# A change to a kernel

A Trainium2 kernel in raw Bass. Each change is traced through the code before it is run; then its result is given, and at the end why.

## The inputs

The reference program's inputs, by name, type and shape:

~~~text
x: float32 [12500, 128]
src: int32 [412500]
dst: int32 [412500]
edge_attr_32: float32 [412500, 32]
edge_weight: float32 [412500]
L0_gnn_w_in: float32 [128, 64]
L0_gnn_b_in: float32 [64]
L0_gnn_w_f1: float32 [32, 64]
L0_gnn_b_f1: float32 [64]
L0_gnn_w_f2: float32 [64, 64]
L0_gnn_b_f2: float32 [64]
L0_gnn_w_o1: float32 [64, 128]
L0_gnn_b_o1: float32 [128]
L0_gnn_w_o2: float32 [128, 128]
L0_gnn_b_o2: float32 [128]
L1_gnn_W: float32 [128, 128]
L1_gnn_b: float32 [128]
L1_gnn_gamma: float32 [128]
L1_gnn_beta: float32 [128]
~~~

## The kernel

This version passes the check below. Parts that the changes do not touch are left out, as marked.

~~~python
from contextlib import ExitStack
import concourse.bass as bass
from concourse import mybir
F32 = mybir.dt.float32
BF16 = mybir.dt.bfloat16
I32 = mybir.dt.int32
U32 = mybir.dt.uint32
F16 = mybir.dt.float16
ALU = mybir.AluOpType
ACT = mybir.ActivationFunctionType
AX = mybir.AxisListType
P = 128
N, E = 12500, 412500
D, F, R = 128, 64, 32
J = 8
# ... lines 16 to 48 left out
NBK = HI
BT = 36
# ... lines 51 to 56 left out
SEG = (13, 8)
# ... lines 58 to 64 left out
HA, HB = 13, 8
HG = 32
# ... lines 67 to 70 left out
def free(g):
    return g + 1
# ... lines 73 to 109 left out
class Memory:
    def __init__(self, nc, ctx):
# ... lines 112 to 138 left out
        self.ps = ctx.enter_context(nc.psum_tensor("ps", [P, 8, 512], F32))
# ... lines 140 to 144 left out
        self.hi16 = self.big[:, 22128:23792].bitcast(BF16)
        self.hb16 = self.big[:, 23792:25456].bitcast(BF16)
        self.work = self.big[:, 16128:16128 + WORK]
# ... lines 148 to 169 left out
        self.iota_w = view(P, P)
# ... lines 171 to 195 left out
def zero_table(eng, table, width, zeros, done):
    flat = table.rearrange("(p r) d -> p (r d)", p=P)
    per = NT * width // P // 3
    for t in range(3):
        n = per // ZERO_COLS
        eng.dma_start(flat[:, t * per:(t + 1) * per].rearrange("p (n c) -> p n c", n=n),
                      zeros[:, :].unsqueeze(1).to_broadcast([P, n, ZERO_COLS])).then_inc(done, 16)
# ... lines 203 to 210 left out
def setup_stages(nc, m, io):
    ps, work = m.ps, m.work
# ... lines 213 to 232 left out
    hot = m.arena[:, 8192:8192 + (HA + HB) * HG * J // 2].bitcast(BF16)
    hot_a = hot[:, 0:HA * HG * J].rearrange("p (g a j) -> p g a j", a=HA, j=J)
    hot_b = hot[:, HA * HG * J:].rearrange("p (g b j) -> p g b j", b=HB, j=J)
# ... lines 236 to 268 left out
    with ExitStack() as ctx:
# ... lines 270 to 318 left out
        def _(act):
# ... lines 320 to 329 left out
            act.dma_start(m.bin_s.rearrange("o (t d) -> o t d", t=B),
                          io["b_in"].rearrange("(o i d) -> o i d", o=1, i=1).to_broadcast([1, B, F])).then_inc(s_w, 16)
            act.dma_start(b2_f, io["b_f2"].rearrange("(o d) -> o d", o=1).to_broadcast([3, F])).then_inc(s_b2in, 16)
            act.dma_start(m.bo1_s[:, :], io["b_o1"].rearrange("(p o) -> p o", o=1)).then_inc(s_w, 16)
            act.dma_start(m.bo2_s[:, :], io["b_o2"].rearrange("(o d) -> o d", o=1).to_broadcast([NP, D])).then_inc(s_w, 16)
# ... lines 335 to 342 left out
            def stage(before, here, after):
                if here and not (isinstance(here[0], int) and here[0] + 2 >= NB):
# ... lines 345 to 377 left out
        def _(pool):
# ... lines 379 to 385 left out
            nc.gpsimd.iota(m.iota_w[:, :], [[1, P]], base=0, channel_multiplier=0,
# ... lines 387 to 415 left out
        def _(pe):
# ... lines 417 to 433 left out
            for c in range(GC):
                t = pe.matmul(psM[:, c * P:(c + 1) * P], lim[:, c:c + 1].to_broadcast([P, P]), m.ident[:, :],
# ... lines 436 to 445 left out
            def count_digits(k):
                pe.wait_ge(s_hot, ready(k, 0))
                for g in range(HG):
                    mm = pe.matmul(psB, hot[:, HA * J * g:HA * J * (g + 1)], hot[:, HA * HG * J + HB * J * g:HA * HG * J + HB * J * (g + 1)], start=False, stop=False,
# ... lines 450 to 481 left out
        def _(dve):
# ... lines 483 to 510 left out
            nc.vector.tensor_reduce(tile_min, v, AX.X, ALU.min).then_inc(s_tile, 1)
            nc.vector.tensor_reduce(tile_max, v, AX.X, ALU.max).then_inc(s_tile, 1)
            nc.vector.tensor_copy(mid, fg["dst"].rearrange("p (n e) -> p n e", e=CHUNK)[:, :, CHUNK // 2]).then_inc(s_tile, 1)
            dve.wait_ge(s_tile, 3)
            nc.vector.tensor_reduce(lim[:, 0:GC], tile_min.rearrange("p (c t) -> p c t", c=GC), AX.X, ALU.min).then_inc(s_lim, 1)
            nc.vector.tensor_reduce(lim[:, GC:2 * GC], tile_max.rearrange("p (c t) -> p c t", c=GC), AX.X,
                                    ALU.max).then_inc(s_lim, 1)
            for edge, off in zip((tile_min, tile_max), tile_off):
                nc.vector.tensor_tensor(off.rearrange("p (k t) -> p k t", t=TILES), edge.rearrange("p (k t) -> p k t", t=TILES),
                                        mid.unsqueeze(2).to_broadcast([P, 8, TILES]), ALU.subtract).then_inc(s_tile, 1)
# ... lines 521 to 523 left out
            for t, (w, n) in enumerate(FIRST):
                nc.vector.tensor_scalar(strays[:, 0, t, :], tile_off[0].rearrange("p (k t) -> p t k", t=TILES)[:, t, :],
                                        float(w), float(NT), ALU.is_lt, ALU.mult)
                last = nc.vector.tensor_scalar(strays[:, 1, t, :], tile_off[1].rearrange("p (k t) -> p t k", t=TILES)[:, t, :],
                                               float(w + n - 1), float(NT), ALU.is_gt, ALU.mult)
# ... lines 529 to 534 left out
            nc.vector.tensor_reduce(widest, spans, AX.X, ALU.max).then_inc(s_lim, 1)
# ... lines 536 to 543 left out
            nc.vector.tensor_copy(m.hi16, hi_int).then_inc(s_dig, 1)
# ... lines 545 to 553 left out
            nc.vector.tensor_scalar(m.stat, m.hi16, float(BROWS), None, ALU.mult).then_inc(s_dig, 1)
            dve.wait_ge(s_own, 5)
            nc.vector.tensor_scalar(own, m.iota_w[:, 0:J], pid[:, 1:2], None, ALU.is_equal)
            nc.vector.tensor_scalar(fold_up, m.iota_w[:, 0:HA], pid[:, 2:3], None, ALU.is_equal).then_inc(s_own, 1)
            nc.vector.tensor_scalar(pid[:, 3:4], pid[:, 2:3], 1.0, None, ALU.subtract).then_inc(s_own, 1)
            dve.wait_ge(s_own, 7)
            nc.vector.scalar_tensor_tensor(fold, m.iota_w[:, 0:HA], pid[:, 3:4], fold_up, ALU.is_equal,
                                           ALU.subtract).then_inc(s_fold, 1)
            nc.vector.tensor_scalar(inner, pid[0:HA, 0:1], float(HA - 1), None, ALU.is_lt)
            nc.vector.tensor_scalar(extra, pid[0:HA, 0:1], float(HA - 1), float(HPADS), ALU.is_ge, ALU.mult).then_inc(s_fold, 1)
            dve.wait_ge(s_dig, 6)
            def count_buckets(t):
                nc.vector.tensor_tensor(diag, psB.rearrange("p (b j) -> p b j", b=HB),
                                        own[0:HA * J, :].unsqueeze(1).to_broadcast([HA * J, HB, J]), ALU.mult).then_inc(s_count, 1)
                dve.wait_ge(s_count, 2 * t + 1)
                nc.vector.tensor_reduce(per_b[:, HB * t:HB * t + HB], diag, AX.X, ALU.add).then_inc(s_count, 1)
            def digit_hots(k):
# ... lines 571 to 577 left out
                for a in range(HA):
                    nc.vector.tensor_scalar(hot_a[:, :, a, :], m.hi16[:, cols].rearrange("p (g j) -> p g j", j=J), float(HB * a), None, ALU.is_ge)
# ... lines 580 to 582 left out
            hi_of = m.hi16.rearrange("p (g j) -> p g j", j=J)
            rank_of = m.stat.rearrange("p (g j) -> p g j", j=J)
            half = GPAD // 2
            def mark_twins(n):
                d, part = n % (J - 1) + 1, slice(half * (n // (J - 1)), half * (n // (J - 1)) + half)
                same = twins[:, 0:half * (J - d)].rearrange("p (g j) -> p g j", g=half)
                dve.wait_ge(s_twin, 2 * n)
                nc.vector.tensor_tensor(same, hi_of[:, part, d:J], hi_of[:, part, 0:J - d], ALU.is_equal).then_inc(s_twin, 1)
                dve.wait_ge(s_twin, 2 * n + 1)
                nc.vector.tensor_tensor(rank_of[:, part, d:J], rank_of[:, part, d:J], same, ALU.add).then_inc(s_twin, 1)
# ... lines 593 to 616 left out
            nc.vector.tensor_scalar(b2_row, b2_high, m.ident[0:3, 0:1], None, ALU.mult).then_inc(s_b2, 1)
# ... lines 618 to 621 left out
            nc.vector.scalar_tensor_tensor(b2_row, b2_mid, m.ident[0:3, 1:2], b2_row, ALU.mult, ALU.add).then_inc(s_b2, 1)
            dve.wait_ge(s_b2, 6)
            for j in range(J):
                nc.vector.scalar_tensor_tensor(m.b2_s[:, F * j:F * j + F], b2_low, m.ident[0:3, 2:3], b2_row,
                                               ALU.mult, ALU.add).then_inc(s_b2, 1)
# ... lines 627 to 632 left out
            lead = start[:, :, 0].unsqueeze(2).to_broadcast([1, NBT, GB])
# ... lines 634 to 638 left out
            nc.vector.tensor_scalar(bounds[:, 0:DENSE], bounds[:, 0:DENSE], 0.0, float(NT), ALU.is_lt, ALU.mult).then_inc(s_bound, 1)
            dve.wait_ge(s_bound, 3)
            nc.vector.tensor_reduce(limits[:, 0:1], bounds, AX.X, ALU.max)
            nc.vector.tensor_reduce(limits[:, 1:2], psS[0:1, 0:P], AX.X, ALU.max).then_inc(s_bound, 1)
# ... lines 643 to 646 left out
            nc.vector.tensor_scalar(cnt, psN, -1.0, None, ALU.mult).then_inc(s_broken, 1)
# ... lines 648 to 656 left out
            nc.vector.tensor_scalar(short, short, inner, None, ALU.mult).then_inc(s_broken, 1)
            dve.wait_ge(s_broken, 8)
            nc.vector.tensor_reduce(worst, broken, AX.X, ALU.max).then_inc(s_broken, 1)
            dve.wait_ge(s_folded, 2)
            nc.vector.tensor_scalar(limits[:, 2:3], psV, float(NT), None, ALU.mult).then_inc(s_bound, 1)
            dve.wait_ge(s_bound, 5)
            dve.wait_ge(s_split, 2 * NB + 2)
            nc.vector.tensor_scalar(m.negwin[:, :], m.base_bc[:, :], work[:, 5950:5951], -1.0, ALU.add, ALU.mult).then_inc(s_bc, 1)
            nc.vector.tensor_reduce(flag_f, limits, AX.X, ALU.max).then_inc(s_fl, 1)
# ... lines 666 to 670 left out
        for t in range(3):
            body(3 * i + t, t, i)
    for b in range(NBK - NBK % 3, NBK):
        body(b, b % 3, b // 3)
def bucket_rows(b):
    return BT if isinstance(b, int) and b == NBK - 1 else REST
def slot_of(part, here):
    return (here[1] - SEG_FROM[part[0]]) % 2
def staged_parts(eng, n, stage):
    def near(g):
        return [(k, k % 2, k // 2) if 0 <= k < n else None for k in (g - 1, g, g + 1)]
    def part(g):
        for phase, at in enumerate(SEG_FROM):
            if at <= g <= at + NBK - 1:
                return phase, g - at
        return None
    def loop(a, z):
        with eng.Fori(0, (z - a) // 2) as i:
            for c in (a, a + 1):
                at = part(a)
                stage(*[(2 * i + k, k % 2, i + k // 2) for k in (c - 1, c, c + 1)],
                      (at[0], 2 * i + c - SEG_FROM[at[0]]) if at else None)
    def alone(g):
        stage(*near(g), part(g))
    alone(-1)
    alone(0)
    loop(1, SEG_FROM[0])
    alone(SEG_FROM[0])
    loop(SEG_FROM[0] + 1, SEG_FROM[0] + NBK - 1)
    alone(SEG_FROM[0] + NBK - 1)
    alone(SEG_FROM[1])
    loop(SEG_FROM[1] + 1, SEG_FROM[1] + NBK - 1)
    alone(SEG_FROM[1] + NBK - 1)
    loop(SEG_FROM[1] + NBK, n - 2)
    for g in (n - 2, n - 1, n):
        alone(g)
def filter_layer(nc, m, io):
    sems = filter_stages(nc, m, io)
    nc.clear_and_free_semaphores(sems)
    nc.all_engine_barrier()
def filter_stages(nc, m, io):
    ps, work = m.ps, m.work
    def slots(at, width, n=2):
        return [work[:, at + width * s:at + width * s + width] for s in range(n)]
    attr = slots(0, J * R)
    weight = slots(512, J)
    hwin = [v.bitcast(BF16) for v in slots(528, 3 * F // 2)]
    drow = [v[0:2, :].bitcast(BF16) for v in slots(720, GE // 2)]
    attrT = work[:, 1744:2000]
    log1p = work[:, 2000:2512]
    relu = work[:, 2512:3024]
    hid = slots(3024, 512)
    pick = [v.bitcast(BF16) for v in slots(4048, J * P // 2)]
    weighed = work[:, 5072:5584]
    hot = work[:, 5584:5584 + NBK * J // 2].bitcast(BF16).rearrange("p (h j) -> p h j", j=J)
    msg = work[:, 7664:8176]
# ... lines 727 to 734 stand in the diff
    count = slots(11576, 1)
    degrow = m.arena[0:1, :]
    seg = [m.xs_wide[:, SEG[0] * MROW // 2 * t:SEG[0] * MROW // 2 * (t + 1)].bitcast(BF16).rearrange("p (r c) -> p r c", c=MROW)
           for t in range(2)]
    seg_hot = m.xs_wide[:, 2522:2522 + P * SEG[0] // 2].bitcast(BF16)
    seg_low = m.xs_wide[:, 3354:3362].bitcast(BF16)
    seg_small = m.xs_wide[:, 3362:3362 + F]
    seg_agg = [m.xs_wide[:, 3426 + F * t:3426 + F * t + F] for t in range(2)]
    node_early = m.xs_wide[:, 3554:3554 + P * BT // 2].bitcast(BF16).rearrange("p (n r) -> p n r", r=BT)
    bucket = [m.arena[:, BT * MROW // 2 * t:BT * MROW // 2 * (t + 1)].bitcast(BF16).rearrange("p (r c) -> p r c", c=MROW)
              for t in range(3)]
    node_hot = [v.bitcast(BF16) for v in slots(0, P * BT // 2, 3)]
    node_of = work[:, 6912:9216].bitcast(BF16).rearrange("p (n r) -> p n r", r=BT)
    low_bits = [v.bitcast(BF16) for v in slots(9216, BT // 2, 3)]
    sums = slots(9280, 3 * F, 3)
    small = slots(9856, F, 3)
    agg = slots(10048, F, 3)
    before_rest = slots(10240, 2 * F, 3)
    first_parts = slots(10624, F, 3)
    e_attr, e_weight = attr, weight
    e_srow = [v[0:2, :].bitcast(BF16) for v in slots(544, GE // 2)]
    e_attrT = work[:, 2832:3088]
    e_log1p = work[:, 3088:3600]
    e_relu = work[:, 3600:4112]
    e_hid = slots(4112, 512)
    gidx = [v.bitcast(U32) for v in slots(11788, J)]
    grow = slots(5136, J * F)
    one_lo = work[:, 6160:6672].bitcast(BF16)
    one_hi = work[:, 6672:6672 + 396].bitcast(BF16)
    same = [v.bitcast(BF16) for v in slots(7136, J * P // 2)]
    e_weighed = work[:, 8160:8672]
    e_msg = work[:, 8672:9184]
    parts = [v.bitcast(BF16) for v in slots(9184, 3 * J * F // 2)]
    summed = slots(10720, J * F)
    e_sidx = [v.bitcast(U32) for v in slots(11744, J)]
    earlier = slots(11760, J)
    first = work[:, 11776:11776 + J]
    dst_i = work[:, 2592:2592 + J].bitcast(I32)
    lo_i = work[:, 2600:2600 + J].bitcast(I32)
    hi_i = work[:, 2608:2608 + J].bitcast(I32)
    lo_f = work[:, 2616:2616 + J]
    hi_f = work[:, 2624:2624 + J]
    NHI = NT // P
    deg_hl = work[0:NHI, 8160:8160 + P]
    tabs = work[0:NP, 0:K * B * F].rearrange("p (k n) -> p k n", k=K)
    half_sum = [work[0:NP, 1024 + 256 * t:1280 + 256 * t] for t in range(3)]
    ps_deg = ps[0:1, 0, 0:P]
    ps_seg = ps[:, 0, P:P + 3 * F]
    ps_hid = ps[:, 1, :]
    ps_filt = ps[:, 2, :]
# ... lines 785 to 790 stand in the diff
    e_ps_sum = ps[:, 4, :]
    e_ps_src = ps[:, 5:7, :].rearrange("p a b -> p (a b)")
    e_ps_dst = ps[:, 7, :]
    sems = []
    with ExitStack() as ctx:
        def sem(name):
            sems.append(nc.alloc_semaphore(name="filter_" + name))
            return sems[-1]
        edges_in = [sem("edges_loaded0"), sem("edges_loaded1")]
        window_in = [sem("window_loaded0"), sem("window_loaded1")]
        gathered = [sem("rows_gathered0"), sem("rows_gathered1")]
        scattered = m.scattered
        attr_turned, attr_copied, hid_made, ln_made, hid_done = (
            sem("attr_turned"), sem("attr_copied"), sem("hid_made"), sem("ln_made"), sem("hid_done"))
        act_steps, window_turn = sem("act_steps"), sem("window_turn")
        src_out, dst_out, same_done, far_done, pick_done = (
            sem("src_broadcast"), sem("dst_broadcast"), sem("same_done"), sem("far_done"), sem("pick_done"))
        filt_made, row_picked, weighed_done, msg_done = (
            sem("filter_made"), sem("rows_picked"), sem("weighed_done"), sem("msg_done"))
        high_done, rest_done, mid_done, low_done = sem("high_done"), sem("rest_done"), sem("mid_done"), sem("low_done")
        sum_made, sum_copied, first_done, idx_done = (
            sem("sum_made"), sem("sum_copied"), sem("first_done"), sem("idx_done"))
        hot_done, prefix_made, rank_mul, rank_done, total_made = (
            sem("rank_hots"), sem("prefix_made"), sem("rank_products"), sem("rank_done"), sem("total_made"))
        hots_added, holes_put, deg_zeroed = sem("rank_hots_added"), sem("holes_put"), sem("deg_zeroed")
        deg_turned, deg_added, gidx_done, pool_turn = (
            sem("deg_turned"), sem("deg_added"), sem("gidx_done"), sem("pool_turn"))
        digits, onehots, deg_counted, deg_stored = (
            sem("dst_digits"), sem("onehots_done"), sem("deg_counted"), sem("deg_stored"))
        deg_final, tables_put, srcT_done = sem("deg_final"), sem("tables_put"), sem("srcT_done")
        bucket_in = [sem(f"bucket_loaded{t}") for t in range(3)]
        parts_in, parts_out = [sem(f"parts_loaded{t}") for t in range(3)], [sem("parts_stored0"), sem("parts_stored1")]
        seg_in = [sem("segment_loaded0"), sem("segment_loaded1")]
        seg_seen = sem("segment_seen")
        seg_lows, seg_hots, seg_summed, seg_halves, seg_folded = (
            sem("segment_lows"), sem("segment_hots"), sem("segment_summed"), sem("segment_halves"), sem("segment_folded"))
        x_back, parts_added = sem("x_loaded_again"), sem("parts_added")
        agg_out = [sem(f"agg_stored{t}") for t in range(3)]
        low_put, nodes_hot, bucket_summed, sums_out, halves, agg_done = (
            sem("low_bits"), sem("node_hots"), sem("bucket_summed"), sem("sums_copied"), sem("agg_halves"), sem("agg_done"))
        tabs_in, added_up, agg_put = sem("tables_in"), sem("tables_summed"), sem("agg_put")
        block = ctx.enter_context(nc.Block())
        def load_attr(sp, g, s, last):
            at = E - GE if last else g * GE
            sp.dma_start(attr[s], io["edge_attr"][bass.ds(at, GE), :].rearrange("(p j) r -> p (j r)", p=P)).then_inc(edges_in[s], 16)
        def load_weight(sp, g, s, last):
            at = E - GE if last else g * GE
            sp.dma_start(weight[s], io["edge_weight"][bass.ds(at, GE)].rearrange("(p j) -> p j", p=P)).then_inc(window_in[s], 16)
        def sync_windows(sp):
            def load_edges(g, s, last=False):
                load_attr(sp, g, s, last)
                sp.dma_start(drow[s], m.dst_hl[bass.ds(g, 1), :, :].rearrange("o t e -> (o t) e")).then_inc(edges_in[s], 16)
            def load_window(g, s, last=False):
                load_weight(sp, g, s, last)
                base = sp.value_load(m.base_i[0:1, bass.ds(g, 1)], min_val=0, max_val=N)
                sp.dma_start(hwin[s], m.h_parts[bass.ds(base, P), :]).then_inc(window_in[s], 16)
            def turn(k, s):
# ... lines 848 to 858 left out
            sp.dma_start(degrow.rearrange("o (n c) -> o n c", c=ZERO_COLS),
                         m.zeros[0:1, :].unsqueeze(1).to_broadcast([1, NT // ZERO_COLS, ZERO_COLS])).then_inc(deg_zeroed, 16)
# ... lines 861 to 865 left out
            def load_seg(phase, k, s):
                q = (NBK - 1) * phase + k
                if phase == 1 and isinstance(k, int) and k == 0:
                    sp.wait_ge(seg_summed, NBK)
                if not isinstance(k, int) or k >= 2:
# ... lines 871 to 923 left out
            def load_bucket(b, t):
                if isinstance(b, int) and b == NBK - 1:
# ... lines 926 to 936 left out
            def turn(b, t, i):
                if not isinstance(b, int):
# ... lines 939 to 942 left out
                if not isinstance(b, int):
# ... lines 944 to 1007 left out
        def pe_windows(pe):
# ... lines 1009 to 1022 left out
                pe.wait_ge(ln_made, free(g))
                for q in range(4):
                    mm = pe.matmul(ps_hid[:, P * q:P * q + P], m.w1_s[:, q % 2, :], attrT[:, P * (q // 2):P * (q // 2) + P],
                                   start=True, stop=True)
                mm.then_inc(hid_made, 1)
            def rows(g, s, turn):
                pe.wait_ge(window_in[s], 32 * (turn + 1))
                pe.wait_ge(pick_done, ready(g, 0))
                pe.wait_ge(msg_done, free(g))
                for j in range(J):
                    for n in range(3):
                        mm = pe.matmul(ps_row[:, F * j:F * j + F], pick[s][:, P * j:P * j + P], hwin[s][:, F * n:F * n + F],
                                       start=(n == 0), stop=(n == 2))
                mm.then_inc(row_picked, 1)
            def filters(g, s):
                pe.wait_ge(hid_done, ready(g, 1))
                pe.wait_ge(weighed_done, free(g))
                pe.matmul(ps_filt, m.ones3[:, :], m.b2_s[:, :], start=True, stop=False, skip_group_check=True)
                for q in range(J // 2):
                    mm = pe.matmul(ps_filt[:, P * q:P * q + P], hid[s][:, P * q:P * q + P], m.w2_s[:, :],
                                   start=False, stop=(q == J // 2 - 1), skip_group_check=True)
                mm.then_inc(filt_made, 1)
            def prefix(g):
                pe.wait_ge(hots_added, ready(g, 0))
                pe.matmul(ps_rank, lower, tile_hot, start=False, stop=False, skip_group_check=True).then_inc(prefix_made, 1)
            def degrees(g, s):
                pe.wait_ge(deg_added, free(g))
                pe.matmul(ps_deg, count[s], m.ident[:, :], start=True, stop=True).then_inc(deg_turned, 1)
            def totals(g):
                pe.wait_ge(rank_mul, ready(g, 0))
                pe.matmul(ps_rank, m.below[:, :], tile_hot, start=False, stop=False, skip_group_check=True).then_inc(total_made, 1)
            def sum_seg(phase, k, s):
                q = (NBK - 1) * phase + k
                n = SEG[phase]
                pe.wait_ge(seg_hots, q + 2)
                pe.wait_ge(seg_folded, q + 1)
                hots = seg_hot[:, 0:P * n].rearrange("p (n r) -> p n r", r=n)
                for r in range(n):
                    mm = pe.matmul(ps_seg, hots[:, :, r], seg[s][:, r, 0:3 * F], start=(r == 0), stop=(r == n - 1))
                mm.then_inc(seg_summed, 1)
            def stage(before, here, after, part):
                if part and not (isinstance(part[1], int) and part[1] == 0):
                    sum_seg(part[0], part[1] - 1, slot_of(part, here) ^ 1)
                if after:
                    turn_attr(*after)
                    spread_dst(*after[:2])
                    hidden(after[0])
                if here:
                    prefix(here[0])
                    rows(*here)
                    filters(*here[:2])
                    degrees(*here[:2])
                    totals(here[0])
            pe.sem_inc(row_picked, 2)
            pe.sem_inc(filt_made, 2)
            pe.sem_inc(hid_made, 1)
# ... lines 1079 to 1086 stand in the diff
                pe.wait_ge(nodes_hot, b + 4)
                pe.wait_ge(sums_out, b + 1)
                n = bucket_rows(b)
                hots = node_hot[t][:, 0:P * n].rearrange("p (n r) -> p n r", r=n)
                for r in range(n):
                    mm = pe.matmul(ps_bucket[t], hots[:, :, r], bucket[t][:, r, 0:3 * F], start=(r == 0), stop=(r == n - 1))
                mm.then_inc(bucket_summed, 1)
            thirds(pe, add_bucket)
        def pe_general(pe):
            def hidden(g, s, turn):
                pe.wait_ge(edges_in[s], 32 * (turn + 1))
                pe.wait_ge(ln_made, free(g))
                for q in range(2):
                    t = pe.transpose(e_ps_attr[:, P * q:P * q + P], e_attr[s][:, P * q:P * q + P], m.ident[:, :])
                t.then_inc(attr_turned, 1)
                pe.wait_ge(attr_copied, ready(g, 1))
                for q in range(4):
                    mm = pe.matmul(ps_hid[:, P * q:P * q + P], m.w1_s[:, q % 2, :], e_attrT[:, P * (q // 2):P * (q // 2) + P],
                                   start=True, stop=True)
                mm.then_inc(hid_made, 1)
            def spread_src(g, s):
                pe.wait_ge(same_done, free(g))
                for q in range(2):
                    mm = pe.matmul(e_ps_src[:, 512 * q:512 * q + 512], m.split[:, :], e_srow[s][:, 512 * q:512 * q + 512],
                                   start=True, stop=True)
                mm.then_inc(src_out, 1)
            def filters(g, s):
                pe.wait_ge(hid_done, ready(g, 1))
                pe.wait_ge(weighed_done, free(g))
                pe.matmul(ps_filt, m.ones3[:, :], m.b2_s[:, :], start=True, stop=False, skip_group_check=True)
                for q in range(J // 2):
                    mm = pe.matmul(ps_filt[:, P * q:P * q + P], e_hid[s][:, P * q:P * q + P], m.w2_s[:, :],
                                   start=False, stop=(q == J // 2 - 1), skip_group_check=True)
                mm.then_inc(filt_made, 1)
            def degrees(g, s, turn):
                pe.wait_ge(window_in[s], 16 * (turn + 1))
                pe.wait_ge(onehots, ready(g, 0))
                for j in range(J):
                    mm = pe.matmul(e_ps_dst[0:NHI, 0:P], one_hi.rearrange("p (j h) -> p j h", j=J)[:, j, :],
                                   one_lo[:, P * j:P * j + P], start=False, stop=False, skip_group_check=True)
                mm.then_inc(deg_counted, 1)
            def add_rows(g, s):
                pe.wait_ge(same_done, ready(g, 1))
                pe.wait_ge(low_done, ready(g, 1))
                pe.wait_ge(sum_copied, free(g))
                for j in range(J):
                    for n in range(3):
                        at = J * F * n + F * j
                        mm = pe.matmul(e_ps_sum[:, F * j:F * j + F], same[s][:, P * j:P * j + P], parts[s][:, at:at + F],
                                       start=(n == 0), stop=(n == 2))
                mm.then_inc(sum_made, 1)
            def stage(before, here, after):
                if after:
                    hidden(*after)
                if here:
                    degrees(*here)
# ... lines 1143 to 1173 left out
        def act_windows(act):
# ... lines 1175 to 1208 left out
            act.wait_ge(tables_put, 6)
            for a, z in ((0, WIDE), (WIDE, NP)):
                act.dma_start(m.xs_flat[a:z, 0:X_USED], io["x"].rearrange("(p c) d -> p (c d)", p=NP)[a:z, 0:X_USED]).then_inc(x_back, 16)
            def copy_sums(b, t, i):
                act.wait_ge(bucket_summed, b + 4)
                act.wait_ge(agg_done, b + 1)
                nc.scalar.copy(sums[t], ps_bucket[t]).then_inc(sums_out, 1)
            thirds(act, copy_sums)
            act.wait_ge(x_back, 32)
        def act_general(act):
            act.sem_inc(attr_copied, 1)
            act.sem_inc(ln_made, 1)
            act.sem_inc(sum_copied, 1)
            def stage(before, here, after):
                if after:
                    g = after[0]
                    act.wait_ge(attr_turned, ready(g, 0))
                    act.wait_ge(hid_made, free(g))
                    nc.scalar.copy(e_attrT, e_ps_attr).then_inc(attr_copied, 1)
                if before:
                    g, s, _ = before
                    act.wait_ge(msg_done, ready(g, 1))
                    act.wait_ge(sum_made, free(g))
                    nc.scalar.copy(parts[s][:, 0:J * F], e_msg).then_inc(high_done, 1)
                if after:
                    act_log1p(act, after[0], e_log1p, e_relu, 0)
                if before:
                    g, s, _ = before
                    act.wait_ge(rest_done, ready(g, 0))
                    nc.scalar.copy(parts[s][:, J * F:2 * J * F], e_msg).then_inc(mid_done, 1)
                if after:
                    act_log1p(act, after[0], e_log1p, e_relu, 1)
                if before:
                    g, s, _ = before
                    act.wait_ge(sum_made, ready(g, 2))
                    for k in range(K):
                        act.wait_ge(m.agg_added[k], 32 * g + ZEROED - 32)
                    nc.scalar.copy(summed[s], e_ps_sum).then_inc(sum_copied, 1)
            for k in range(K):
                act.wait_ge(m.agg_added[k], ZEROED)
            staged(act, G, stage)
        @block.scalar
        def _(act):
            act.preload_act_table_set("natural_log_exp_and_others")
            flag = act.value_load(m.flag_i[0:1, 0:1], min_val=0, max_val=1)
            with act.If(flag == 1):
                act_windows(act)
            with act.Else():
                act_general(act)
            act.wait_ge(attr_copied, G)
        def dve_hidden(dve, g, hid, relu, log1p):
            dve.wait_ge(ln_made, ready(g, 1))
            dve.wait_ge(filt_made, free(g))
            nc.vector.tensor_tensor(hid, relu, log1p, ALU.add).then_inc(hid_done, 1)
        def dve_weigh(dve, g, s, weighed):
            dve.wait_ge(filt_made, ready(g, 2))
            nc.vector.tensor_tensor(weighed.rearrange("p (j f) -> p j f", j=J), ps_filt.rearrange("p (j f) -> p j f", j=J),
# ... lines 1266 to 1272 stand in the diff
            dve.sem_inc(nodes_hot, 3)
            dve.sem_inc(deg_added, 1)
            dve.wait_ge(tables_put, 4)
            dve.wait_ge(deg_zeroed, 16)
            def message(g, s):
                dve_weigh(dve, g, s, weighed)
# ... lines 1279 to 1295 stand in the diff
                                        row[s][:, :, 0:F], ALU.subtract).then_inc(rest_done, 1)
            def low(g, s):
                nc.vector.scalar_tensor_tensor(row[s][:, :, 3 * F], m.hi16[:, bass.ds(g * J, J)], -float(P),
                                               m.srcF[:, bass.ds(g * J, J)], ALU.mult, ALU.add)
                dve.wait_ge(mid_done, ready(g, 0))
                nc.vector.tensor_tensor(row[s][:, :, 2 * F:3 * F], msg.rearrange("p (j f) -> p j f", j=J), row[s][:, :, F:2 * F],
                                        ALU.subtract).then_inc(low_done, 1)
            def places(g, s):
                dve.wait_ge(rank_done, ready(g, 0))
                nc.vector.tensor_tensor(sidx[s], rank[s], m.stat[:, bass.ds(g * J, J)], ALU.add).then_inc(idx_done, 1)
            def degrees(g):
                base = dve.value_load(m.base_i[0:1, bass.ds(g, 1)], min_val=0, max_val=N)
                dve.wait_ge(deg_turned, ready(g, 2))
                here = degrow[:, bass.ds(base, P)]
                nc.vector.tensor_tensor(here, here, ps_deg, ALU.add).then_inc(deg_added, 1)
                dve.wait_ge(deg_added, ready(g, 1))
            def fold_seg(phase, k, s):
                q = (NBK - 1) * phase + k
                dve.wait_ge(seg_summed, q + 2)
                dve.sem_inc(seg_seen, 1)
                nc.vector.tensor_copy(seg_small, ps_seg[:, 2 * F:3 * F]).then_inc(seg_halves, 1)
                dve.wait_ge(seg_halves, 2 * q + 1)
                nc.vector.tensor_tensor(seg_small, seg_small, ps_seg[:, F:2 * F], ALU.add).then_inc(seg_halves, 1)
                dve.wait_ge(seg_halves, 2 * q + 2)
                dve.wait_ge(parts_out[s], part_stores(phase, s, k))
                nc.vector.tensor_tensor(seg_agg[s], seg_small, ps_seg[:, 0:F], ALU.add).then_inc(seg_folded, 1)
            def hot_seg(phase, k, s):
                q = (NBK - 1) * phase + k
                n = SEG[phase]
                dve.wait_ge(seg_in[s], seg_loads(phase, s, k))
                dve.wait_ge(seg_hots, q + 1)
# ... lines 1327 to 1333 stand in the diff
            def part_stores(phase, s, k):
                return 16 * (((NBK - s) // 2) * phase + 1) + 8 * (k - s)
            def stage(before, here, after, part):
# ... lines 1337 to 1343 stand in the diff
                    degrees(before[0])
                    rest(*before[:2])
                if here:
                    ranks(*here[:2])
                if before:
                    low(*before[:2])
# ... lines 1350 to 1357 stand in the diff
            dve.sem_inc(seg_hots, 1)
            nc.vector.tensor_copy(node_early, m.iota_w[:, :].unsqueeze(2).to_broadcast([P, P, BT])).then_inc(tables_put, 1)
            dve.wait_ge(tables_put, 5)
            staged_parts(dve, G, stage)
            dve.sem_inc(deg_final, 1)
            dve.wait_ge(total_made, free(G))
            dve.wait_ge(bucket_in[0], 16)
            nc.vector.tensor_copy(node_of, node_early).then_inc(tables_put, 1)
            dve.wait_ge(tables_put, 6)
            def hot_nodes(b, t, i):
                dve.wait_ge(bucket_in[t], 16 * i + 16)
                dve.wait_ge(nodes_hot, b + 1)
                n = bucket_rows(b)
                nc.vector.tensor_copy(low_bits[t][:, 0:n], bucket[t][:, 0:n, 3 * F]).then_inc(low_put, 1)
                dve.wait_ge(low_put, b + 1)
                dve.wait_ge(bucket_summed, b + 1)
                nc.vector.tensor_tensor(node_hot[t][:, 0:P * n].rearrange("p (n r) -> p n r", r=n), node_of[:, :, 0:n],
                                        low_bits[t][:, 0:n].unsqueeze(1).to_broadcast([P, P, n]), ALU.is_equal).then_inc(nodes_hot, 1)
            thirds(dve, hot_nodes)
        def dve_general(dve):
            nc.vector.tensor_scalar(m.srcT[:, :], m.srcF[:, :], m.trash[:, 0:1], None, ALU.subtract).then_inc(srcT_done, 1)
            dve.wait_ge(srcT_done, 1)
            dve.sem_inc(same_done, 1)
            def hots(g, s):
                nc.vector.tensor_copy(dst_i, m.dstF[:, bass.ds(g * J, J)]).then_inc(digits, 1)
                dve.wait_ge(digits, 5 * g + 1)
                nc.vector.tensor_scalar(hi_i, dst_i, 7, None, ALU.logical_shift_right).then_inc(digits, 1)
                nc.vector.tensor_scalar(lo_i, dst_i, P - 1, None, ALU.bitwise_and).then_inc(digits, 1)
                dve.wait_ge(digits, 5 * g + 3)
                nc.vector.tensor_copy(hi_f, hi_i).then_inc(digits, 1)
                nc.vector.tensor_copy(lo_f, lo_i).then_inc(digits, 1)
                dve.wait_ge(digits, 5 * g + 5)
                dve.wait_ge(deg_counted, free(g))
                for one, width, at in ((one_lo, P, lo_f), (one_hi, NHI, hi_f)):
                    last = nc.vector.tensor_tensor(one.rearrange("p (j h) -> p j h", j=J),
                                                   m.iota_w[:, 0:width].unsqueeze(1).to_broadcast([P, J, width]),
                                                   at.unsqueeze(2).to_broadcast([P, J, width]), ALU.is_equal)
                last.then_inc(onehots, 1)
            def indices(g, s):
                if not isinstance(g, int):
                    dve.wait_ge(msg_done, g)
                nc.vector.tensor_copy(gidx[s], m.dstF[:, bass.ds(g * J, J)]).then_inc(gidx_done, 1)
            def matches(g, s, turn, tiles):
                if 0 in tiles:
                    dve.wait_ge(src_out, ready(g, 0))
                    dve.wait_ge(sum_made, free(g))
                for j in tiles:
                    mm = nc.vector.scalar_tensor_tensor(same[s][:, P * j:P * j + P], e_ps_src.rearrange("p (j e) -> p j e", j=J)[:, j, :],
                                                        m.srcF[:, bass.ds(g * J + j, 1)], m.below[:, :], ALU.is_equal, ALU.mult,
                                                        accum_out=earlier[s][:, j:j + 1])
                if J - 1 in tiles:
                    mm.then_inc(same_done, 1)
            def places(g, s):
                dve.wait_ge(same_done, ready(g, 1))
                nc.vector.scalar_tensor_tensor(first, earlier[s], 1.0, m.srcT[:, bass.ds(g * J, J)], ALU.is_equal,
                                               ALU.mult).then_inc(first_done, 1)
# ... lines 1414 to 1417 left out
            def message(g, s, turn):
# ... lines 1419 to 1421 left out
                nc.vector.tensor_tensor(e_msg, grow[s], e_weighed, ALU.mult).then_inc(msg_done, 1)
# ... lines 1423 to 1501 left out
        def pool_general(pool):
            for k in range(K):
                zero_table(pool, m.agg_tab[k], F, m.zeros, m.agg_added[k])
            def gather(g, s, turn):
                pool.wait_ge(gidx_done, ready(g, 0))
                if not isinstance(g, int):
# ... lines 1508 to 1579 left out
def norm_rows(nc, dve, m, norm, q, s, out):
    dve.wait_ge(norm.rooted, 2 * q + 2)
    for t in range(B):
        last = nc.vector.tensor_scalar(out[:, D * t:D * t + D], xs_row(m, q, t), norm.pair[s][:, t, 0:1],
                                       norm.rstd[s][:, t:t + 1], ALU.subtract, ALU.mult)
    last.then_inc(norm.normed, 1)
def norm_shift(nc, dve, norm, q, s):
    dve.wait_ge(norm.rooted, 2 * q + 2)
    nc.vector.scalar_tensor_tensor(norm.shift[s], norm.pair[s][:, :, 0], -1.0, norm.rstd[s], ALU.mult,
                                   ALU.mult).then_inc(norm.shifted, 1)
# ... lines 1590 to 1595 left out
def node_update(nc, m, io):
    ps, work = m.ps, m.work
# ... lines 1598 to 1612 left out
    with ExitStack() as ctx:
# ... lines 1614 to 1630 left out
        def _(sp):
# ... lines 1632 to 1648 left out
            def stage(at):
                if at[3] and not (isinstance(at[3][0], int) and at[3][0] < 2):
# ... lines 1651 to 1664 left out
        def _(pool):
            pool.sem_inc(y_low, 1)
            def add_bias(g):
                rows_here = m.xs[:, bass.ds(g * B, B), :]
                nc.gpsimd.tensor_tensor(rows_here, rows_here, m.bo2_s[:, :].unsqueeze(1).to_broadcast([NP, B, D]),
# ... lines 1670 to 1746 left out
        def _(act):
# ... lines 1748 to 1759 left out
            def copy_agg(g):
                act.wait_ge(agg_turned, ready(g, 2))
                if not isinstance(g, int) or g:
                    act.wait_ge(hid_made, g)
                nc.scalar.copy(aggT, ps_a).then_inc(agg_copied, 1)
            def copy_x(g):
                act.wait_ge(x_turned, ready(g, 2))
                if not isinstance(g, int) or g:
# ... lines 1768 to 1855 left out
def graph_layer(nc, m, io):
    ps, work = m.ps, m.work
# ... lines 1858 to 1865 left out
    earlier = slots(7270, J)
# ... lines 1867 to 1879 left out
    with ExitStack() as ctx:
# ... lines 1881 to 2027 left out
        def dense_hots(dve):
# ... lines 2029 to 2081 left out
            for t in range(4):
                wide = min(P, 448 - P * t)
                nc.vector.tensor_scalar(m.iota_half[:, P * t:P * t + wide], m.iota_w[:, 0:wide], float(P * t), None,
# ... lines 2085 to 2087 left out
            nc.vector.tensor_tensor(mine, mine, m.base_bc[:, DENSE:G].unsqueeze(2).to_broadcast([P, NPG, J]),
                                    ALU.subtract).then_inc(placed, 1)
            nc.vector.tensor_scalar(m.six, m.trash[0:CB, 0:1], float(TRASH), -float(SLOTS), ALU.subtract,
                                    ALU.mult).then_inc(sel_done, 1)
            dve.wait_ge(sel_done, 1)
            nc.vector.tensor_scalar(m.sel_t, m.iota_w[0:CB, :], m.six, None, ALU.add).then_inc(sel_done, 1)
# ... lines 2094 to 2096 left out
            nc.vector.scalar_tensor_tensor(m.sel, m.sel_t, float(SLOTS - 1), m.sel, ALU.is_le, ALU.mult).then_inc(sel_done, 1)
# ... lines 2098 to 2114 left out
            nc.vector.tensor_scalar(code, hi, float(HALF), float(SHIFT), ALU.is_ge, ALU.mult).then_inc(digits, 1)
            nc.vector.tensor_tensor(d4, d4, m.mid.unsqueeze(2).to_broadcast([P, 4, CHUNK]), ALU.subtract).then_inc(digits, 1)
# ... lines 2117 to 2119 left out
            nc.vector.scalar_tensor_tensor(code, dst, float(HALF), code, ALU.mult, ALU.add).then_inc(digits, 1)
# ... lines 2121 to 2267 left out
        def same_rows(dve, g, s):
            dve.wait_ge(dst_out, ready(g, 0))
            dve.wait_ge(sum_made, free(g))
            for j in range(J):
                mm = nc.vector.scalar_tensor_tensor(same[s][:, P * j:P * j + P], ps_dst.rearrange("p (j e) -> p j e", j=J)[:, j, :],
                                                    m.dstF[:, bass.ds(g * J + j, 1)], m.below[:, :], ALU.is_equal, ALU.mult,
# ... lines 2274 to 2278 left out
            nc.vector.scalar_tensor_tensor(first, earlier[s], 1.0, dstT, ALU.is_equal, ALU.mult).then_inc(first_done, 1)
# ... lines 2280 to 2287 left out
        def _(dve):
# ... lines 2289 to 2293 left out
            with dve.Else():
# ... lines 2295 to 2301 left out
                with dve.Fori(0, NB) as q:
                    dve.wait_ge(tabs_in, q * (16 * K) + 16 * K)
                    nc.vector.tensor_reduce(total, tabs.rearrange("p (k n) -> p n k", k=K), AX.X, ALU.add).then_inc(tot_done, 1)
# ... lines 2305 to 2308 left out
def norm_and_store(nc, m, io):
    ps, work = m.ps, m.work
# ... lines 2311 to 2320 left out
    with ExitStack() as ctx:
# ... lines 2322 to 2385 left out
        def _(dve):
            dve.sem_inc(scaled, 2)
            def scale_sums(q, s, turn):
                here = m.arena[:, bass.ds(q * BW, BW)]
                dve.wait_ge(spread, ready(q, 2))
                nc.vector.tensor_tensor(here, here, ps_d[s], ALU.mult).then_inc(scaled, 1)
# ... lines 2392 to 2405 left out
            nc.vector.tensor_tensor(scale, std, m.gbb[:, 1:2], ALU.mult).then_inc(bn_ready, 1)
            dve.wait_ge(bn_agg, 4)
            dve.wait_ge(bn_ready, 2)
            nc.vector.tensor_tensor(mean_scale, mean_b, scale, ALU.mult).then_inc(bn_ready, 1)
# ... lines 2410 to 2450 left out
~~~

## The check

Each version is built for the chip and then run in the instruction-level simulator with its race detector on. The run must end, and the outputs must be finite and agree with the reference within bounds. A version can fail by a data race, a semaphore race, a deadlock, NaN or inf, wrong values, a read of memory that it has not written, or a refusal by the build. The simulator fills memory that was never written with NaN and refuses most reads of bytes that still belong to an earlier tile.

## Change 1, to the kernel above

~~~diff
--- before.py
+++ after.py
@@ -727,8 +727,7 @@
     row = [v.bitcast(BF16).rearrange("p (j c) -> p j c", j=J) for v in slots(8176, J * MROW // 2)]
     far = work[:, 9728:10240].bitcast(BF16)
     tile_hot = m.spare[:, 0:NBK]
-    prod = work[:, 10240:10240 + NBK * J].rearrange("p (h j) -> p h j", j=J)
-    digit = work[:, 11024:11024 + NBK * J // 2].bitcast(BF16).rearrange("p (h j) -> p h j", j=J)
+    prod = work[:, 10240:10240 + NBK * J].rearrange("p (j h) -> p j h", j=J)
     lower = work[:, 11416:11544]
     sidx = [v.bitcast(U32) for v in slots(11544, J)]
     rank = slots(11560, J)
@@ -785,6 +784,7 @@
     ps_row = ps[:, 3, :]
     ps_rank = ps[:, 4, 0:NBK]
     ps_attr = ps[:, 5, 0:2 * P]
+    ps_count = ps[:, 4, P:2 * P]
     ps_dst = ps[:, 6:8, :].rearrange("p a b -> p (a b)")
     ps_bucket = [ps[:, t, 0:3 * F] for t in range(3)]
     e_ps_attr = ps[:, 1, 0:2 * P]
@@ -1079,8 +1079,8 @@
             pe.sem_inc(total_made, 1)
             pe.sem_inc(deg_turned, 2)
             pe.sem_inc(bucket_summed, 3)
+            pe.wait_ge(tables_put, 4)
             pe.matmul(ps_rank, m.zeros[0:1, 0:P], m.zeros[0:1, 0:NBK], start=True, stop=False, skip_group_check=True)
-            pe.wait_ge(tables_put, 4)
             pe.sem_inc(seg_summed, 1)
             staged_parts(pe, G, stage)
             def add_bucket(b, t, i):
@@ -1266,7 +1266,7 @@
                                     weight[s].unsqueeze(2).to_broadcast([P, J, F]), ALU.mult).then_inc(weighed_done, 1)
             dve.wait_ge(weighed_done, ready(g, 1))
         def dve_windows(dve):
-            nc.vector.tensor_copy(digit, m.iota_w[:, 0:NBK].unsqueeze(2).to_broadcast([P, NBK, J])).then_inc(tables_put, 1)
+            nc.vector.tensor_copy(ps_count, m.iota_w[:, :]).then_inc(tables_put, 1)
             nc.vector.tensor_scalar(lower, m.below[:, :], -1.0, 1.0, ALU.mult, ALU.add).then_inc(tables_put, 1)
             for s in range(2):
                 nc.vector.memset(row[s][:, :, MROW - 1:MROW], 0.0).then_inc(tables_put, 1)
@@ -1279,17 +1279,19 @@
                 dve.wait_ge(row_picked, ready(g, 2))
                 dve.wait_ge(low_done, free(g))
                 nc.vector.tensor_tensor(msg, ps_row, weighed, ALU.mult).then_inc(msg_done, 1)
-            def rank_hots(g):
-                nc.vector.tensor_tensor(hot, digit, m.hi16[:, bass.ds(g * J, J)].unsqueeze(1).to_broadcast([P, NBK, J]),
+            def rank_hots(g, part):
+                dve.wait_ge(total_made, free(g))
+                nc.vector.tensor_tensor(hot, ps_count[:, 0:NBK].unsqueeze(2).to_broadcast([P, NBK, J]), m.hi16[:, bass.ds(g * J, J)].unsqueeze(1).to_broadcast([P, NBK, J]),
                                         ALU.is_equal).then_inc(hot_done, 1)
+                if part and not (isinstance(part[1], int) and part[1] == NBK - 1):
+                    hot_seg(*part)
                 dve.wait_ge(hot_done, ready(g, 0))
-                dve.wait_ge(total_made, free(g))
                 nc.vector.tensor_reduce(tile_hot, hot, AX.X, ALU.add).then_inc(hots_added, 1)
             def ranks(g, s):
                 dve.wait_ge(prefix_made, ready(g, 0))
-                nc.vector.tensor_tensor(prod, hot, ps_rank.unsqueeze(2).to_broadcast([P, NBK, J]), ALU.mult).then_inc(rank_mul, 1)
+                nc.vector.tensor_tensor(prod.rearrange("p j h -> p h j"), hot, ps_rank.unsqueeze(2).to_broadcast([P, NBK, J]), ALU.mult).then_inc(rank_mul, 1)
                 dve.wait_ge(rank_mul, ready(g, 0))
-                nc.vector.tensor_reduce(rank[s], prod.rearrange("p h j -> p j h"), AX.X, ALU.add).then_inc(rank_done, 1)
+                nc.vector.tensor_reduce(rank[s], prod, AX.X, ALU.add).then_inc(rank_done, 1)
             def rest(g, s):
                 dve.wait_ge(high_done, ready(g, 0))
                 nc.vector.tensor_tensor(msg.rearrange("p (j f) -> p j f", j=J), msg.rearrange("p (j f) -> p j f", j=J),
@@ -1327,7 +1329,8 @@
                 nc.vector.tensor_copy(seg_low[:, 0:n], seg[s][:, 0:n, 3 * F]).then_inc(seg_lows, 1)
                 dve.wait_ge(seg_lows, q + 1)
                 dve.wait_ge(seg_summed, q + 1)
-                nc.vector.tensor_tensor(seg_hot[:, 0:P * n].rearrange("p (n r) -> p n r", r=n), node_early[:, :, 0:n],
+                nc.vector.tensor_tensor(seg_hot[:, 0:P * n].rearrange("p (n r) -> p n r", r=n),
+                                        ps_count.unsqueeze(2).to_broadcast([P, P, n]),
                                         seg_low[:, 0:n].unsqueeze(1).to_broadcast([P, P, n]), ALU.is_equal).then_inc(seg_hots, 1)
             def seg_loads(phase, s, k):
                 return 16 * (((NBK - s) // 2) * phase + 1) + 8 * (k - s)
@@ -1337,7 +1340,7 @@
                 if before:
                     message(*before[:2])
                 if here:
-                    rank_hots(here[0])
+                    rank_hots(here[0], (*part, slot_of(part, here)) if part else None)
                 if part and not (isinstance(part[1], int) and part[1] == 0):
                     fold_seg(part[0], part[1] - 1, slot_of(part, here) ^ 1)
                 if before:
@@ -1350,8 +1353,6 @@
                     places(*before[:2])
                 if after:
                     dve_hidden(dve, after[0], hid[after[1]], relu, log1p)
-                if part and not (isinstance(part[1], int) and part[1] == NBK - 1):
-                    hot_seg(part[0], part[1], slot_of(part, here))
             for t in range(2):
                 dve.sem_inc(parts_out[t], 16)
             dve.sem_inc(seg_folded, 1)
~~~

### Trace

1. The hunks, in order.
- H1: `prod` keeps `work[:, 10240:...]`, now viewed `p j h`; `digit` is removed.
- H2: new `ps_count = ps[:, 4, P:2 * P]`, columns 128 to 255 of bank 4, the bank of `ps_rank`.
- H3: on PE, `wait_ge(tables_put, 4)` moves in front of the zeroing matmul into `ps_rank`.
- H4: the first VectorE copy writes `m.iota_w` into `ps_count`, not `digit`; still one increment of `tables_put`.
- H5: `rank_hots` waits on `total_made` first, reads `ps_count`, and calls `hot_seg` inside; `ranks` writes and reduces `prod` in the new layout.
- H6: `hot_seg` compares against `ps_count` in place of `node_early`.
- H7: `stage` passes `(*part, slot_of(part, here))`.
- H8: the late call of `hot_seg` goes.

2. Do the columns overlap? `work` gives `hot` the span from 5584 and `weighed` ends there; `prod` from 10240 ran up to `digit` at 11024, which is 784 = NBK·8, so NBK = 98. `digit` took 392 words, to 11416, where `lower` starts, which agrees. `ps_rank` is columns 0 to 97 and `ps_count` 128 to 255: disjoint bytes, same bank, all four quadrants. The Trainium skill, "PSUM — Partial Sum Buffer", states that two engines on one bank and quadrant collide even at different columns, so every VectorE access to `ps_count` must be ordered against every PE write to bank 4.

3. Legality. `ps` is F32, so the copy into `ps_count` is a 4-byte write. Each of the two `is_equal` instructions has one PSUM input (`ps_count`) and one SBUF input (`m.hi16`, `seg_low`), both from partition 0. The shapes are [P, 98, 8] and [P, 128, n]. The values are the column index 0 to 127 from `iota(m.iota_w, [[1, P]], base=0, channel_multiplier=0)`, the same that `digit` and `node_early` held, and exact in fp32.

4. First write of `ps_count` against the zeroing matmul. VectorE increments `tables_put` with the copy (1), `lower` (2) and two memsets (3, 4), each attached to its instruction. PE now waits for 4 before the `start=True` matmul, so the copy is complete. VectorE itself has `dve.wait_ge(tables_put, 4)` before any read, which covers the same-engine read after write. The value 5 comes from the `node_early` copy, issued after that wait, so 4 is met only by the four named increments. The `start=True` matmul clears written-bits over the bank, not data, and no matmul targets columns 128 to 255 in this branch: `ps_count` survives. `e_ps_sum` in bank 4 belongs to the general branch, the other side of the flag.

5. The value of `ready`. Its definition is left out; the counts fix it. `weighed_done` has no printed seed and `dve.wait_ge(weighed_done, ready(g, 1))` follows its increment; `hid_made` style pairs use seed 1 with `ready(g, 1)`, `filt_made` seed 2 with `ready(g, 2)`. With `free(g) = g + 1` and `total_made` seeded by 1, `ready(g, k)` reads as g + 1 + k, and `hot_done` waited at `ready(g, 0)` after the g-th increment gives g + 1, which agrees. The seed lines of `weighed_done` stand among those left out.

6. PE writes to bank 4 in steady state: `prefix(g)` waits `hots_added >= g + 1`, `totals(g)` waits `rank_mul >= g + 1` and raises `total_made` to g + 2. VectorE in stage g: wait `total_made >= g + 1` (totals(g−1) complete), read `ps_count` for `hot`, `hot_seg` reads `ps_count`, wait `hot_done`, reduce, increment `hots_added`. So for g = 1: totals(0) done at value 2, then the read. For a middle g = 50: value 51 means totals(49) done. For g = G−1 the same. The lower side closes for g ≥ 1.

7. Is the read for g = 0 ordered after the zeroing matmul? `rank_hots(0)` waits `total_made >= 1`. That value comes from `pe.sem_inc(total_made, 1)`, which stands before `pe.wait_ge(tables_put, 4)` and before the matmul into `ps_rank`. The wait is met by the seed and says nothing of the matmul. The matmul carries no `then_inc`.

8. Is there another path? Before `rank_hots(0)`, VectorE runs `alone(-1)`, where only `after` = (0, 0, 0) is set. That calls `dve_hidden(dve, 0, ...)`, which waits `ln_made >= ready(0, 1)` = 2. `ln_made` has seed 1 on ScalarE and its next increment comes from `act_log1p` on `ps_hid`, which `hidden(0)` writes and signals with `mm.then_inc(hid_made, 1)`. Those matmuls are issued after the zeroing matmul, and the Trainium skill, "TensorE: Matmul & The Clock Gate", states that matmuls start and end in program order. The body of `act_log1p` is left out, but ScalarE cannot read `ps_hid` in a race-free kernel without a wait that covers those matmuls. So zeroing matmul, `hid_made`, `ln_made` = 2, then `rank_hots(0)`: the suspicion of step 7 closes through `dve.wait_ge(ln_made, ready(g, 1))`.

9. Upper side: is the `hot_seg` read finished before `prefix(g)` writes bank 4? The first read is covered by `dve.wait_ge(hot_done, ready(g, 0))`. The `hot_seg` compare increments `seg_hots`, and the reduce that follows waits only on `hot_done`. The link to `prefix(g)` is the completion of the later reduce on the same in-order VectorE queue. The reduce reads 784 elements and begins behind the compare; its completion increment comes after the earlier instruction has consumed its inputs. This is a read followed by a foreign write, not the same-engine read-after-write that the skill warns of. The kernel leans on the same form elsewhere (`last.then_inc(onehots, 1)`), yet this remains the thinnest ordering in the change.

10. Does the earlier `hot_seg` deadlock? In the stage with part k, q = 97·phase + k, it waits `seg_summed >= q + 1`. With seed 1, sum number q' raises it to q' + 2, so it needs sum q−1. PE does `sum_seg(k−1)` first in the same stage, waiting `seg_hots >= q + 1` (hot q−1, previous stage) and `seg_folded >= q` (fold q−2, previous stage). For k = 1: needs `seg_hots` 2 and `seg_folded` 1 (seed). For k = 0, phase 1: q = 97 needs sum 96, made at phase 0, k = 97. All are earlier on VectorE.

11. `seg_in[s]` now is awaited before `fold_seg(k−1)`. `load_seg` prints a wait on `seg_summed` of NBK for phase 1, k = 0, met by sum 96; the wait for k ≥ 2 is left out. The slot of k was last used by k−2, whose sum and `seg_seen` increment fall in the previous stage, so a wait on those is met. The slot argument is the same `slot_of(part, here)`, and the guard for k = 97 is kept.

12. `hot` overwrite and `prod`. `hot` of g is written after totals(g−1), which waited for `rank_mul` of g−1, so the last reader is done. `prod` is written through the view `p h j` over memory `p j h`, matching `hot`, and the reduce over X sums h into [P, 8]. `ranks(g)` reads `ps_rank` between `prefix_made` and `rank_mul`, unchanged. `tile_hot` is still written after the `total_made` wait.

13. Weighing. No step leads to a certain fault. The riskiest new access is the `ps_count` read in `hot_seg`, held off `prefix(g)` only by the `hots_added` increment of the following reduce and off totals(g−1) by `dve.wait_ge(total_made, free(g))`. Next is the g = 0 read, closed through `ln_made`. The forecast is a pass, with a bank-4 race as the main remaining risk.

Verdict before the run: it passes the check (chance of passing: 72 in 100).

### Result

The version passed the check. It also gave the right result on a Trainium2 chip.

## Why change 1 passed

A near version failed with a data race:

~~~text
PsumBankConflict: PSUM bank conflict (core 0): PE WRITE(ps) and the earlier DVE WRITE(ps) both use PSUM bank 4, partitions 0-31, and nothing orders them: the earlier instruction is DVE instruction #440 and engine PE is only synchronized with DVE instructions through #439.
Prior Instruction I-4148 : DVE TensorCopy out=[dt.float32@ps_set+2176:[[4096, 128], [1, 128]]] in=[dt.float32@big_set+31360:[[33084, 128], [1, 128]]]  update:S[filter_tables_put]++1
[cut]
~~~

From that version to this one:

~~~diff
--- before.py
+++ after.py
@@ -1080,6 +1080,6 @@
             pe.sem_inc(deg_turned, 2)
             pe.sem_inc(bucket_summed, 3)
+            pe.wait_ge(tables_put, 4)
             pe.matmul(ps_rank, m.zeros[0:1, 0:P], m.zeros[0:1, 0:NBK], start=True, stop=False, skip_group_check=True)
-            pe.wait_ge(tables_put, 4)
             pe.sem_inc(seg_summed, 1)
             staged_parts(pe, G, stage)
~~~

The rule comes from the Trainium skill, "PSUM — Partial Sum Buffer": two engines on one bank and quadrant at once collide, even at disjoint columns. `ps_count = ps[:, 4, P:2 * P]` shares bank 4 with `ps_rank`, so the new VectorE copy into it must be ordered against the zeroing matmul into `ps_rank`.

`pe.wait_ge(tables_put, 4)`, moved in front of that matmul, gives the order. The value 4 needs the increments of the copy, of `lower` and of the two memsets, each attached to its instruction.

The near version left the wait behind the matmul. Its message names I-4148, a TensorCopy to `ps_set+2176` that raises `filter_tables_put`: 4 × 512 + 128 = 2176, the start of `ps_count`. PE was synchronised with VectorE through #439 only, and the copy is #440. The PE instruction is cut from the message; the zeroing matmul is the only instruction that the diff moves behind the wait, and the other printed matmuls into `ps_rank` follow that wait in both versions. The original kernel has the same late wait, safe there because the copy wrote `digit` in SBUF.

The near version on a chip: not run. By the skill, an overlap raises a collision error and the VectorE write is mostly dropped. The later reads of `ps_count` lie between `dve.wait_ge(total_made, free(g))` and the `hots_added` increment.

The trace in hindsight. Step 4 decided it: the moved wait holds the matmul behind the copy into `ps_count`. Step 13 ranked the `hot_seg` read and the g = 0 read as the risks and omitted the pair that the near version broke.

Among the steps resting on left-out lines: 5 (`ready`, the seed of `weighed_done`), 8 (`act_log1p`, and a seed of `ln_made` printed only in `act_general`, not in `act_windows`), 11 (the wait in `load_seg` for k ≥ 2). The pass settles steps 8, 9 and 11 for the race detector and for deadlock; the chip run gave the right result once.

To carry over. When a constant table moves from SBUF into spare columns of a PSUM bank that matmuls write, check its first write and each read against every matmul into that bank, the one-off zeroing matmul included. For the first write, confirm that a wait stands between it and that matmul and is met by an increment that proves the earlier of the two complete, not by a seed.
